# A change to a kernel

A Trainium2 kernel in raw Bass. Each change is traced through the code before it is run; then its result is given, and at the end why.

## The inputs

The reference program's inputs, by name, type and shape:

~~~text
L0_attn_x: float32 [8, 256, 128]
L0_attn_Wq: float32 [128, 1024]
L0_attn_Wk: float32 [128, 1024]
L0_attn_Wv: float32 [128, 256]
L0_attn_Wo: float32 [256, 128]
L0_attn_Wg: float32 [128, 8]
L0_attn_bg: float32 [8]
L0_attn_Wog: float32 [128, 256]
L0_ffn_weight: float32 [128, 128]
L0_ffn_bias: float32 [128]
L1_attn_q_w: float32 [128, 128]
L1_attn_q_b: float32 [128]
L1_attn_k_w: float32 [128, 128]
L1_attn_k_b: float32 [128]
L1_attn_v_w: float32 [128, 128]
L1_attn_v_b: float32 [128]
L1_attn_o_w: float32 [128, 128]
L1_attn_o_b: float32 [128]
L1_ffn_router_w: float32 [128, 16]
L1_ffn_wg_r: float32 [16, 128, 32]
L1_ffn_wu_r: float32 [16, 128, 32]
L1_ffn_wd_r: float32 [16, 32, 128]
L1_ffn_wg_s: float32 [2, 128, 64]
L1_ffn_wu_s: float32 [2, 128, 64]
L1_ffn_wd_s: float32 [2, 64, 128]
~~~

## The kernel

This version passes the check below. Parts that the changes do not touch are left out, as marked.

~~~python
from contextlib import ExitStack
import concourse.bass as bass
from concourse import mybir
ALU = mybir.AluOpType
ACT = mybir.ActivationFunctionType
AX = mybir.AxisListType
F32 = mybir.dt.float32
BF16 = mybir.dt.bfloat16
U32 = mybir.dt.uint32
RMAX = bass.bass_isa.ReduceOp.max
P = 128
B, S, D = 8, 256, 128
C = S // P
H, DV = 8, 32
# ... lines 15 to 17 left out
NH, HD = 16, 8
QG = 4
NE, ME = 16, 32
# ... lines 21 to 26 stand in the diff
    import numpy as np
    beta, thr = np.float32(0.95), np.float32(1.0)
    def spikes(cur):
# ... lines 30 to 46 left out
def wait_apart(eng, semaphore, value, met):
    value = value if isinstance(value, int) else eng.to_reg(value)
    eng.wait_ge(*met)
    eng.wait_ge(semaphore, value)
class Chain:
    def __init__(self, eng, sem, index, per):
        self.eng, self.sem, self.index, self.per, self.k = eng, sem, index, per, 0
    def link(self, ins):
        self.k += 1
        ins.then_inc(self.sem, 1)
    def meet(self):
        self.eng.wait_ge(self.sem, self.index * self.per + self.k)
    def __call__(self, ins, met=None):
        self.link(ins)
        value = self.index * self.per + self.k
        if met is None:
            self.eng.wait_ge(self.sem, value)
        else:
            wait_apart(self.eng, self.sem, value, met)
    def end(self):
        assert self.k == self.per, f"{self.k} links, {self.per} counted on"
def fused_layers(nc, a, out):
    x_dram = a["x"].rearrange("b (c p) d -> b p c d", p=P)
    out_dram = out.rearrange("b (c p) d -> b p c d", p=P)
    with ExitStack() as ctx:
        def sb(name, shape, dt=F32):
            return ctx.enter_context(nc.sbuf_tensor(name, shape, dt))
# ... lines 74 to 84 left out
        vb_r, ob_r = rows[:, H + D:H + 2 * D], rows[:, H + 2 * D:H + 3 * D]
        ident, later, upto = cst[:, 0:P], cst[:, P:2 * P], cst[:, 2 * P:3 * P]
        gmask = cst[:, 3 * P:3 * P + 4]
        rev = cst[:, 3 * P + 4:3 * P + 4 + NE]
        head_of = cst[:, 3 * P + 4 + NE:3 * P + 4 + NE + H]
        esel = cst[0:3 * NE, 3 * P + 4 + NE + H:]
        identb = sb("identb", [P, P], BF16)
# ... lines 92 to 94 left out
        wfT = sb("wfT", [P, D], BF16)
        half = sb("half", [P, 2])
        xa = sb("xa", [P, B * C, D])
# ... lines 98 to 100 left out
        lp = sb("lp", [P, B * C, P], BF16)
# ... lines 102 to 105 left out
        wq_t = sb("wq_t", [P, 2, D])
        q8 = sb("q8", [P, B * C, D], BF16)
        xs = sb("xs", [P, 2, C, D]); xT = sb("xT", [P, 2, S])
# ... lines 109 to 114 left out
        rs = sb("rs", [P, C, D]); bn = sb("bn", [P, C, 6]); mv = sb("mv", [P, C, 2]); rstd = sb("rstd", [P, 2, C])
        qy = sb("qy", [P, C, D]); q8T = sb("q8T", [P, S], BF16)
        fb = sb("fb", [P, C, D], BF16)
        x2T = sb("x2T", [P, S]); cur = sb("cur", [P, 3, S])
        n1 = sb("n1", [P, 3, S], BF16); n2 = sb("n2", [P, 3, S], BF16)
        qn = sb("qn", [P, 2, S], BF16); kn = sb("kn", [P, S], BF16); km = sb("km", [P, 2, QG, S], BF16)
        va = sb("va", [P, 2, C, NH, 32])
        ee = sb("ee", [P, 2, 4, C, S])
        tq = sb("tq", [P, QG, C * 4, 32]); rd = sb("rd", [P, QG, C * 4]); on = sb("on", [P, C * 4, QG, HD])
        aT = sb("aT", [P, S])
        arA = sb("arA", [P, C, D]); abn = sb("abn", [P, C, 6]); amv = sb("amv", [P, C, 2]); ars = sb("ars", [P, 2, C])
# ... lines 126 to 132 stand in the diff
        yo = sb("yo", [P, 2, C, D])
        bank = [ctx.enter_context(nc.psum_tensor(f"bank{i}", [P, 512], F32)) for i in range(8)]
        two = [bank[0], bank[2]]
        wqk_in = sem("wqk_in"); w_in = sem("w_in"); w2_in = sem("w2_in"); c_in = sem("c_in"); cst_in = sem("cst_in")
        x0_in = [sem("x0_in_first"), sem("x0_in_second")]; x0T_ps = sem("x0T_ps"); x0T_sb = sem("x0T_sb"); z_ps = sem("z_ps"); z_sb = sem("z_sb")
        am_ps = sem("am_ps"); am_sb = sem("am_sb"); gate = sem("gate"); la_sb = sem("la_sb"); setup = sem("setup")
        half_sb = sem("half_sb")
# ... lines 140 to 148 left out
        q8_sb = sem("q8_sb"); q8T_ps = sem("q8T_ps"); q8T_sb = sem("q8T_sb"); f_ps = sem("f_ps"); f_rd = sem("f_rd")
        x2_sb = sem("x2_sb"); x2T_ps = sem("x2T_ps"); x2T_sb = sem("x2T_sb"); qk_ps = sem("qk_ps"); qk_sb = sem("qk_sb")
        vv_ps = sem("vv_ps"); vv_sb = sem("vv_sb"); qk_n = sem("qk_n"); km_sb = sem("km_sb"); va_sb = sem("va_sb"); xo_sb = sem("xo_sb")
        sc_ps = sem("sc_ps"); e_sb = sem("e_sb"); pv_ps = sem("pv_ps"); tr_sb = sem("tr_sb"); aT_sb = sem("aT_sb")
        w_ps = sem("w_ps"); w_rd = sem("w_rd"); x3_sb = sem("x3_sb"); x3T_ps = sem("x3T_ps"); x3T_sb = sem("x3T_sb")
        lg_ps = sem("lg_ps"); lg_rd = sem("lg_rd"); lge = sem("lge"); cmb_sb = sem("cmb_sb"); cT_ps = sem("cT_ps")
        cT_sb = sem("cT_sb"); cB_ps = sem("cB_ps"); cB_sb = sem("cB_sb"); up_ps = sem("up_ps"); th_sb = sem("th_sb")
        hb_sb = sem("hb_sb"); hc_sb = sem("hc_sb"); dn_ps = sem("dn_ps"); dn_rd = sem("dn_rd"); yo_sb = sem("yo_sb")
        out_done = sem("out_done"); yo_free = sem("yo_free")
        amv_sb = sem("amv_sb"); ars_sb = sem("ars_sb"); cmv_sb = sem("cmv_sb"); crs_sb = sem("crs_sb")
        dmv_sb = sem("dmv_sb"); drs_sb = sem("drs_sb")
        k_q = sem("k_q"); k_a = sem("k_a"); k_lif = sem("k_lif"); k_n = sem("k_n"); k_c = sem("k_c")
        k_top = sem("k_top"); k_up = sem("k_up"); k_d = sem("k_d")
        c3_sb = sem("c3_sb"); k_c3 = sem("k_c3"); k_pa = sem("k_pa"); k_pc = sem("k_pc"); k_pd = sem("k_pd"); k_fin = sem("k_fin")
        def xg(k):
            return gT[:, 0].rearrange("p h t -> p (h t)")[:, k * B * C * D // 2:(k + 1) * B * C * D // 2].rearrange("p (n d) -> p n d", d=D)
# ... lines 165 to 171 left out
        def steps(eng, body):
# ... lines 173 to 176 left out
                body(m * 2, 0)
                body(m * 2 + 1, 1)
            for i in range(B - 2, B + 2):
                body(i, i % 2)
# ... lines 181 to 187 stand in the diff
            return True, True, True, True
        @block.sync
        def _(sp):
            sp.dma_start(cst[:], a["cst"]).then_inc(cst_in, 16)
            for k in range(2):
                sp.dma_start(xg(k), x_dram[k * B // 2:(k + 1) * B // 2].rearrange("b p c d -> p (b c) d")).then_inc(x0_in[k], 16)
                if k == 0:
                    sp.dma_start(wvg[:], a["wvg"]).then_inc(c_in, 16)
            sp.dma_start(rows[:], a["rows"]).then_inc(c_in, 16)
            for dst, name in ((wqkvo, "wqkvo"), (cols, "cols"), (wr, "wr"), (wup, "wup"), (wdn, "wdn")):
                sp.dma_start(dst[:], a[name]).then_inc(w2_in, 16)
            def load(b, par, p1, p2):
                if p2:
                    sp.wait_ge(r1_sb, b - 1)
                sp.dma_start(xs[:, par], x_dram[bass.ds(b, 1)].rearrange("a p c d -> p (a c) d")).then_inc(x_in[par], 16)
            batches(sp, load)
            def store(b, par, p1, p2):
                sp.wait_ge(yo_sb, b + 1)
                sp.dma_start(out_dram[bass.ds(b, 1)].rearrange("a p c d -> p (a c) d"), yo[:, par]).then_inc(out_done, 16)
# ... lines 207 to 211 left out
        def _(pe):
# ... lines 213 to 228 left out
            pe.wait_ge(c_in, 32)
# ... lines 230 to 360 left out
            def score(i, par, g):
                if g == 0:
                    pe.wait_ge(km_sb, i + 1)
                for half_ in range(2):
                    n = i * 8 + 2 * g + half_ - 1
                    if not (isinstance(n, int) and n < 1):
                        pe.wait_ge(e_sb, n)
                    score_half(i, par, g, half_)
            def values(i, par, g):
                if g == 0:
                    pe.wait_ge(va_sb, i + 1)
                pe.wait_ge(e_sb, i * 8 + 2 * g + 2)
                if g == 2:
                    pe.wait_ge(tr_sb, i * 2 + 1)
                if g == 0 and not (isinstance(i, int) and i < 1):
                    pe.wait_ge(tr_sb, i * 2)
                for c in range(C):
                    for q in range(4):
                        ins = nc.tensor.matmul(bank[4][32 * q:32 * q + 32, (g % 2) * S:(g % 2 + 1) * S],
                                               va[:, par, c, 4 * q + g, :], ee[:, g % 2, q, c, :],
                                               start=(c == 0), stop=(c == C - 1), skip_group_check=True)
                ins.then_inc(pv_ps, 1)
            def step(i, par):
                ahead, core, behind, experts = parts(i)
                aa, cc, mm = i + 1, i - 1, i - 2
                def up(k):
                    bk = up_bank(i, k)
                    for n in range(2):
                        ins = nc.tensor.matmul(bank[bk][:, n * S:(n + 1) * S], wup[:, k, n, :], x3T[:, par, :], start=True, stop=True)
                    ins.then_inc(up_ps, 1)
                def spread(k):
                    for n in range(2):
                        ins = nc.tensor.matmul(bank[6][:, n * S:(n + 1) * S], eselb[:, (2 * k + n) * P:(2 * k + n + 1) * P],
                                               cT[:], start=True, stop=True)
                    ins.then_inc(cB_ps, 1)
                if core:
# ... lines 397 to 404 stand in the diff
                    else:
                        pe.wait_ge(q8_sb, 3)
                        pe.wait_ge(vv_sb, aa)
                    if behind and not (isinstance(i, int) and i < 2):
                        pe.wait_ge(lg_rd, cc)
                    bt = bank[5][:, 0:P].bitcast(BF16)
                    for c in range(C):
# ... lines 412 to 439 stand in the diff
                        pe.wait_ge(f_rd, aa + 1)
                    else:
                        pe.wait_ge(vv_sb, B)
                        pe.wait_ge(lg_rd, cc)
                    for c in range(C):
                        ins = nc.tensor.matmul(bank[5][:, c * P:(c + 1) * P], aT[:, c * P:(c + 1) * P], wqkvo[:, 3, :],
# ... lines 446 to 456 stand in the diff
                        pe.wait_ge(w_rd, cc + 1)
                    for c in range(C):
                        ins = nc.tensor.transpose(bank[5][:, c * P:(c + 1) * P], arA[:, c, :], ident)
                    ins.then_inc(x2T_ps, 1)
                if core:
                    score(i, par, 2)
                if ahead:
                    pe.wait_ge(x2T_sb, aa + 1)
                    for n in range(2):
                        ins = nc.tensor.matmul(bank[5][:, n * S:(n + 1) * S], wqkvo[:, n, :], x2T[:], start=True, stop=True)
                    ins.then_inc(qk_ps, 1)
# ... lines 468 to 484 stand in the diff
                    if ahead:
                        pe.wait_ge(vv_sb, aa + 1)
                    for c in range(C):
                        ins = nc.tensor.transpose(bank[5][:, c * P:(c + 1) * P], crA[:, 1 - par, c, :], ident)
# ... lines 489 to 495 stand in the diff
                    for c in range(C):
                        ins = nc.tensor.matmul(bank[5][:, c * NE:(c + 1) * NE], x3T[:, 1 - par, c * P:(c + 1) * P], wr[:],
# ... lines 498 to 504 stand in the diff
                                pe.wait_ge(hc_sb, mm * (NBLK - 1) + k)
                            src = hc if k else hb
                            ins = nc.tensor.matmul(bank[6][:, c * P:(c + 1) * P], src[:, k, c * P:(c + 1) * P], wdn[:, k, :],
                                                   start=(k == 0), stop=(k == NBLK - 1))
# ... lines 509 to 511 left out
        def _(act):
# ... lines 513 to 533 left out
            nc.scalar.activation(lz[:, 2], lz[:, 1], ACT.Exp, scale=-1.0).then_inc(act_one, 1)
# ... lines 535 to 541 left out
            def attn(b, par, p1, p2):
# ... lines 543 to 570 left out
                nc.scalar.activation(el[:], bank[7][:, 0:256].rearrange("p (g t) -> p g t", g=G2), ACT.Exp).then_inc(we_sb, 1)
# ... lines 572 to 577 left out
            def exps(i, par, g):
                n = i * 4 + g - 1
                if not (isinstance(n, int) and n < 1):
                    act.wait_ge(pv_ps, n)
                for h_ in range(2):
                    act.wait_ge(sc_ps, i * 8 + 2 * g + h_ + 1)
                    for q in (2 * h_, 2 * h_ + 1):
                        ins = nc.scalar.activation(ee[:, g % 2, q], bank[q][:, :].rearrange("p (c t) -> p c t", c=C),
                                                   ACT.Exp, scale=1.0 / (STEPS * STEPS * float(HD) ** 0.5))
                    ins.then_inc(e_sb, 1)
            def step(i, par):
                ahead, core, behind, experts = parts(i)
                aa, cc, mm = i + 1, i - 1, i - 2
                def tanh(k, bk):
                    act.wait_ge(up_ps, mm * NBLK + k + 1)
                    if k >= 2:
                        act.wait_ge(hb_sb, mm * NBLK + k - 1)
                    nc.scalar.activation(th[:, k % 2], bank[bk][:, 0:S], ACT.Tanh, scale=0.5).then_inc(th_sb, 1)
                def spread(k):
                    act.wait_ge(cB_ps, mm * 2 + k + 1)
                    nc.scalar.activation(cB[:, 2 * k:2 * k + 2], bank[6][:, :].rearrange("p (n t) -> p n t", n=2),
                                         ACT.Copy).then_inc(cB_sb, 1)
                if core:
                    exps(i, par, 0)
                if experts:
                    tanh(0, up_bank(i, 0))
                if ahead:
                    act.wait_ge(q8T_ps, aa + 1)
                    if not (isinstance(i, int) and i < 0):
# ... lines 607 to 621 stand in the diff
                        act.wait_ge(vv_ps, aa)
                    nc.scalar.activation(x2T[:], bank[5][:, 0:S], ACT.Copy).then_inc(x2T_sb, 1)
                if core:
                    exps(i, par, 2)
                if ahead:
                    act.wait_ge(qk_ps, aa + 1)
                    if not (isinstance(i, int) and i < 0):
                        act.wait_ge(qk_n, aa)
                    for n in range(2):
# ... lines 631 to 636 stand in the diff
                    act.wait_ge(x3T_ps, cc + 1)
                    nc.scalar.activation(x3T[:, 1 - par], bank[5][:, 0:S], ACT.Copy).then_inc(x3T_sb, 1)
                if core:
                    exps(i, par, 3)
                if ahead:
                    act.wait_ge(qk_n, aa + 1)
                    if not (isinstance(aa, int) and aa < 2):
                        act.wait_ge(pv_ps, aa * 4 - 4)
                    for g in range(QG):
# ... lines 646 to 653 stand in the diff
            nc.gpsimd.memset(half[:], -0.5).then_inc(half_sb, 1)
            nc.gpsimd.memset(va[:], 0.0).then_inc(half_sb, 1)
            gp.wait_ge(half_sb, 2)
            nc.gpsimd.memset(va[:, :, :, :, HD:HD + 1], float(STEPS)).then_inc(half_sb, 1)
            gp.wait_ge(half_sb, 3)
            def take_xT(b, par, p1, p2):
                if p2:
                    wait_apart(gp, s_ps, b * 2 - 2, (half_sb, 3))
                nc.gpsimd.tensor_copy(xT[:, par, :], xTa[:, bass.ds(b, 1), :].rearrange("p a t -> p (a t)")).then_inc(xT_sb, 1)
            gp.wait_ge(x0T_sb, 1)
            take_xT(0, 0, False, False)
            gp.wait_ge(wmax, 1)
            nc.gpsimd.partition_all_reduce(sw[:, 1:2], sw[:, 0:1], P, RMAX).then_inc(wmax_all, 1)
            gp.wait_ge(la_sb, 1)
            def rsqrt(var, tmp, dst, chain, done):
                chain(nc.gpsimd.tensor_scalar(tmp, var, EPS, None, ALU.add))
                nc.gpsimd.tensor_tensor(dst, tmp, half[:, 0:C], ALU.pow).then_inc(done, 1)
            def norm1(b):
                wait_apart(gp, mv_sb, b + 1, (half_sb, 3))
                ch = Chain(gp, c_pow, b, 1)
                rsqrt(mv[:, :, 1], rstd[:, 0], rstd[:, 1], ch, rstd_sb)
                ch.end()
            def attn(b, par, p1, p2):
                if p1:
                    take_xT(b, par, p1, p2)
                    gp.wait_ge(we_ps, b)
                nc.gpsimd.tensor_copy(laB[:].rearrange("p (h v) -> p h v", h=H),
                                      la[:, bass.ds(b * 2 + 1, 1), :].rearrange("p a h -> p (a h)").unsqueeze(2)
                                      .to_broadcast([P, H, DV])).then_inc(laB_sb, 1)
                if p1:
                    norm1(b - 1)
                gp.wait_ge(we_sb, b + 1)
                gp.wait_ge(v_sb, b + 1)
                if p1:
                    gp.wait_ge(st_ps, b)
                nc.gpsimd.tensor_tensor(vw[:].rearrange("p (h v) -> p h v", h=H),
                                        vs[:, par, 0, :].rearrange("p (h v) -> p h v", h=H),
                                        wv[:].unsqueeze(2).to_broadcast([P, H, DV]), ALU.mult).then_inc(vw_sb, 1)
            batches(gp, attn)
            norm1(B - 1)
            gp.wait_ge(xmax, 1)
            nc.gpsimd.partition_all_reduce(sx[:, 1:2], sx[:, 0:1], P, RMAX).then_inc(xmax_all, 1)
            def step(i, par):
                ahead, core, behind, experts = parts(i)
                aa, cc, mm = i + 1, i - 1, i - 2
                def weigh(k):
# ... lines 700 to 728 stand in the diff
                    ch(nc.gpsimd.tensor_scalar(drs[:, 0], dmv[:, :, 1], EPS, None, ALU.add))
                    ch(nc.gpsimd.tensor_tensor(drs[:, 1], drs[:, 0], half[:, 0:C], ALU.pow), met=(half_sb, 3))
                    ch.end()
                    wait_apart(gp, yo_free, mm + 1, (half_sb, 3))
                    for c in range(C):
                        ins = nc.gpsimd.tensor_scalar(yo[:, par, c:c + 1, :], drA[:, c:c + 1, :], dmv[:, c, 0:1], drs[:, 1, c:c + 1],
                                                      ALU.subtract, ALU.mult)
                    ins.then_inc(yo_sb, 1)
            steps(gp, step)
        @block.vector
        def _(dve):
            V = nc.vector
            def quantize(ch, src, scale, y, m, dst):
                ch(V.tensor_scalar(y, src, scale, FP8_MAX, ALU.mult, ALU.min))
                ch(V.tensor_scalar(m.bitcast(U32), y.bitcast(U32), 0x7F800000, None, ALU.bitwise_and))
                ch(V.tensor_scalar(m, m, 2.0 ** -6, 1.5 * 2.0 ** 20, ALU.max, ALU.mult))
                ch(V.scalar_tensor_tensor(y, y, -FP8_MAX, m, ALU.max, ALU.add))
                return V.tensor_tensor(dst, y, m, ALU.subtract)
            def scale_of(ch, s):
                ch(V.tensor_scalar(s[:, 0:1], s[:, 1:2], 1e-12, None, ALU.max))
                ch(V.reciprocal(s[:, 1:2], s[:, 0:1]))
                ch(V.tensor_scalar(s[:, 2:3], s[:, 1:2], FP8_MAX, FP8_MAX, ALU.mult, ALU.min))
                ch(V.reciprocal(s[:, 3:4], s[:, 2:3]))
            one = Chain(dve, dve_one, 0, 100)
            dve.wait_ge(cst_in, 16)
            V.tensor_copy(eselb[:], esel)
            V.tensor_scalar(shut[:], later, -1e30, None, ALU.mult)
            V.tensor_copy(oneh[:], head_of.unsqueeze(2).to_broadcast([P, H, P]))
            V.tensor_copy(identb[:], ident).then_inc(setup, 1)
            one(V.memset(lp[:], 0.0))
            dve.wait_ge(c_in, 32)
            dve.wait_ge(z_ps, 1)
            V.tensor_tensor(lz[:, 0], bank[7][:, 0:B * C * H].rearrange("p (n h) -> p n h", h=H),
                            bg_r.unsqueeze(1).to_broadcast([P, B * C, H]), ALU.add).then_inc(z_sb, 1)
            dve.wait_ge(w_in, 16 * 3)
            one(V.tensor_scalar(wo[:], wo[:], 0.5, None, ALU.mult))
            V.tensor_reduce(sw[:, 0:1], ffw[:], AX.X, ALU.max, apply_absolute_value=True).then_inc(wmax, 1)
            dve.wait_ge(gate, 1)
            V.scalar_tensor_tensor(la[:], lz[:, 3], -1.0, lz[:, 1], ALU.mult, ALU.subtract).then_inc(la_sb, 1)
# ... lines 768 to 773 left out
            V.tensor_copy(lp[:, :, 2 * H:3 * H], cum[:, 1]).then_inc(lp_sb, 1)
# ... lines 775 to 777 left out
            V.tensor_scalar(lnT[:, B:2 * B, :], bt, -1.0, None, ALU.mult).then_inc(lpT2_sb, 1)
# ... lines 779 to 783 left out
            V.tensor_scalar(wdn[:, 0, :], wdn[:, 0, :], 0.5, None, ALU.mult).then_inc(wf_sb, 1)
            def stats(ch, r, bnb, mvb, mv_done):
                for c in range(C):
                    ins = V.bn_stats(bnb[:, c, :], r[:, c, :])
                ch(ins, met=(c_in, 32))
                for c in range(C):
                    ins = V.bn_aggr(mvb[:, c, :], bnb[:, c, :])
                ins.then_inc(mv_done, 1)
# ... lines 792 to 796 left out
            def gate_out(b):
# ... lines 798 to 806 left out
                V.scalar_tensor_tensor(oT[:, :, P:S], ogt[:, :, P:S], 1.0, t1[:], ALU.add, ALU.mult).then_inc(oT_sb, 1)
# ... lines 808 to 816 left out
            def normal(b, ch):
                ch(scaled(rs, mv, rstd, rstd_sb, b, lambda c: xa[:, bass.ds(b * 2 + c, 1), :]))
                ch.link(V.tensor_reduce(amax[:, bass.ds(b, 1)], xa[:, bass.ds(b * 2, 2), :], AX.XY, ALU.max,
                                        apply_absolute_value=True))
                ch.end()
            def attn(b, par, p1, p2):
# ... lines 823 to 825 left out
                for c in range(C):
                    dve.wait_ge(s_ps, b * 2 + c + 1)
                    dve.wait_ge(d_sb, b * 2 + c + 1)
                    for k in range(2):
                        ins = V.tensor_tensor(pp[:, c, 4 * k:4 * k + 4, :], bank[k][:, :].rearrange("p (h t) -> p h t", h=4),
                                              dd[:, c, 4 * k:4 * k + 4, :], ALU.mult)
# ... lines 832 to 838 left out
            V.tensor_reduce(sx[:, 0:1], amax[:, 0:B], AX.X, ALU.max).then_inc(xmax, 1)
            dve.wait_ge(xmax_all, 1)
            scale_of(one, sx)
            one(V.tensor_tensor(scl[:], sx[:, 3:4], sw[:, 3:4], ALU.mult))
            dve.wait_ge(half_sb, 3)
            thr = lif_thresholds()
            def quant(n, b0, b1):
                y, m = (gT[:, k].rearrange("p h t -> p (h t)")[:, 0:(b1 - b0) * S].rearrange("p (c d) -> p c d", d=D)
                        for k in range(2))
# ... lines 848 to 863 stand in the diff
                scaled(qy, amv, ars, ars_sb, aa, lambda c: arA[:, c:c + 1, :]).then_inc(x2_sb, 1)
                ch.end()
            def take_v(aa):
                dve.wait_ge(vv_ps, aa + 1)
                V.tensor_tensor(cur[:, 2, :].rearrange("p (c d) -> p c d", c=C),
                                bank[5][:, 0:S].rearrange("p (c d) -> p c d", c=C),
                                vb_r.unsqueeze(1).to_broadcast([P, C, D]), ALU.add).then_inc(vv_sb, 1)
            def over(n, lo, hi):
                to, before = (n1, n2) if n % 2 == 0 else (n2, n1)
                if n == 0:
                    return V.tensor_scalar(to[:, lo:hi], cur[:, lo:hi], thr[0], None, ALU.is_gt)
                return V.scalar_tensor_tensor(to[:, lo:hi], cur[:, lo:hi], thr[n], before[:, lo:hi], ALU.is_gt, ALU.add)
            def spikes_qk(aa, par):
                if not (isinstance(aa, int) and aa < 2):
                    dve.wait_ge(sc_ps, aa * 8 - 8)
                if not (isinstance(aa, int) and aa < 1):
                    dve.wait_ge(km_sb, aa)
                V.scalar_tensor_tensor(qn[:, par], cur[:, 0], thr[3], n1[:, 0], ALU.is_gt, ALU.add)
                V.scalar_tensor_tensor(kn[:], cur[:, 1], thr[3], n1[:, 1], ALU.is_gt, ALU.add).then_inc(qk_n, 1)
            def spikes_v(aa, par):
                if not (isinstance(aa, int) and aa < 2):
                    dve.wait_ge(pv_ps, aa * 4 - 4)
                V.scalar_tensor_tensor(va[:, par, :, :, 0:HD], cur[:, 2].rearrange("p (c h d) -> p c h d", c=C, h=NH), thr[3],
                                       n1[:, 2].rearrange("p (c h d) -> p c h d", c=C, h=NH), ALU.is_gt, ALU.add)\
                    .then_inc(va_sb, 1)
            def turn(i, pair):
                dve.wait_ge(pv_ps, i * 4 + 2 * pair + 2)
# ... lines 891 to 904 stand in the diff
                V.tensor_tensor(cr[:], bank[5][:, 0:S].rearrange("p (c d) -> p c d", c=C), xa[:, bass.ds(cc * 2, 2), :], ALU.add)\
                    .then_inc(w_rd, 1)
                dve.wait_ge(w_rd, cc + 1)
                ch = Chain(dve, k_c, cc, 1)
                stats(ch, cr, cbn, cmv, cmv_sb)
# ... lines 910 to 947 stand in the diff
                    .then_inc(k_d, 1)
# ... lines 949 to 984 stand in the diff
                    quant(2, 2, B)
                if core:
                    turn(i, 0)
                if ahead:
                    dve.wait_ge(qk_sb, aa + 1)
                    lif = Chain(dve, k_lif, aa, 6)
                    lif.link(over(0, 0, 2))
                if experts:
                    gated(mm, 3, up_bank(i, 3))
                if ahead:
                    if experts:
                        take_v(aa)
                    lif.meet()
                    lif.link(over(1, 0, 2))
                if experts:
                    hidden(mm, 3, up_bank(i, 3))
# ... lines 1001 to 1029 stand in the diff
def kernel(**inputs):
    import numpy as np
    import concourse.bacc as bacc
    from concourse.bass_utils import run_bass_kernel_spmd
    w = {k: np.asarray(v) for k, v in inputs.items()}
    heads = lambda m: m.reshape(D, H, P).transpose(2, 1, 0)
    wide = lambda m: m.transpose(1, 0, 2).reshape(D, -1)
    blocks = lambda m: m.reshape(-1, P, D).transpose(1, 0, 2)
    gates = np.concatenate([wide(w["L1_ffn_wg_s"]), wide(w["L1_ffn_wg_r"])], 1).reshape(D, NBLK, 1, P)
    ups = np.concatenate([wide(w["L1_ffn_wu_s"]), wide(w["L1_ffn_wu_r"])], 1).reshape(D, NBLK, 1, P)
    p = np.arange(P)
    esel = np.zeros((P, NBLK - 1, EPB, ME), np.float32)
    for row in range(3 * NE):
        e = row % NE
        esel[row, e // EPB, e % EPB, :] = 1.0
    cst = np.concatenate([
        np.eye(P), p[:, None] > p[None, :], p[:, None] <= p[None, :],
        (p[:, None] // HD) % QG == np.arange(QG)[None, :],
        np.broadcast_to(np.arange(NE, 0, -1)[None, :], (P, NE)),
        (p[:, None] % H == np.arange(H)[None, :]) & (p[:, None] < 3 * H),
        esel.reshape(P, -1)], 1).astype(np.float32)
    arrays = {
        "x": w["L0_attn_x"],
        "cst": cst,
        "rows": np.broadcast_to(np.concatenate([w["L0_attn_bg"], w["L0_ffn_bias"], w["L1_attn_v_b"], w["L1_attn_o_b"]])[None, :],
                                (P, H + 3 * D)),
        "cols": np.stack([w["L1_attn_q_b"], w["L1_attn_k_b"]], 1),
        "wqT": heads(w["L0_attn_Wq"]), "wkT": heads(w["L0_attn_Wk"]),
# ... lines 1058 to 1073 left out
~~~

## The check

Each version is built for the chip and then run in the instruction-level simulator with its race detector on. The run must end, and the outputs must be finite and agree with the reference within bounds. A version can fail by a data race, a semaphore race, a deadlock, NaN or inf, wrong values, a read of memory that it has not written, or a refusal by the build. The simulator fills memory that was never written with NaN and refuses most reads of bytes that still belong to an earlier tile. The race detector takes semaphore waits and drains, with what follows from them, as order. Queue order serves between TensorE's matmuls and transposes, except in the row-tile case below; on another engine it does not order a compute instruction's write after an earlier compute instruction's read, whatever the distance. It also counts as data races, when nothing orders them, two engines on one PSUM bank and 32-partition quadrant, reads included; two matmuls from different row tiles of one tiling mode into one bank and quadrant; and two Pool instructions in which different Q7 cores both read or both write the same 16 partitions, the cores being counted from each operand's start partition. A wait on an engine's compute instruction covers its earlier compute instructions. Most reads of SBUF or PSUM bytes last written under another tensor's name are refused, padding included.

## Change 1, to the kernel above

~~~diff
--- before.py
+++ after.py
@@ -21,6 +21,7 @@
 NBLK = 5
 EPB = P // ME
 EPS = 1e-5
+FLT_MAX = 3.4028234663852886e38
 FP8_MAX = 448.0
 STEPS = 4
 def lif_thresholds():
@@ -126,7 +127,8 @@
         crA = sb("crA", [P, 2, C, D]); cbn = sb("cbn", [P, C, 6]); cmv = sb("cmv", [P, C, 2]); crs = sb("crs", [P, 2, C])
         drA = sb("drA", [P, C, D]); dbn = sb("dbn", [P, C, 6]); dmv = sb("dmv", [P, C, 2]); drs = sb("drs", [P, 2, C])
         x3T = sb("x3T", [P, 2, S]); cr = sb("cr", [P, C, D])
-        lg = sb("lg", [P, 8, C, NE]); ls = sb("ls", [P, 8, C]); comb = sb("comb", [P, C, NE])
+        lg = sb("lg", [P, 5, C, NE]); ls = sb("ls", [P, 4, C]); m8 = sb("m8", [P, C, 8]); two8 = sb("two8", [P, C, 8])
+        comb = sb("comb", [P, C, NE])
         comb3 = sb("comb3", [P, C, 3, NE], BF16); crest = sb("crest", [P, C, NE])
         cT = sb("cT", [3 * NE, S], BF16); cB = sb("cB", [P, NBLK - 1, S])
         th = sb("th", [P, 2, S]); ha = sb("ha", [P, 2, S]); hb = sb("hb", [P, NBLK, S]); hc = sb("hc", [P, NBLK, S])
@@ -181,7 +183,7 @@
         def loads(b, par):
             return b * 8 - 8 * par + 16
         def up_bank(i, k):
-            return (7, 0, 1, 2, 3)[k] if isinstance(i, int) and i >= B else (7, 7, 7, 6, 7)[k]
+            return (7, 0, 1, 2, 3)[k] if isinstance(i, int) and i >= B else (7, 6, 7, 7, 6)[k]
         def parts(i):
             if isinstance(i, int):
                 return tuple(0 <= n < B for n in (i + 1, i, i - 1, i - 2))
@@ -397,8 +399,6 @@
                     score(i, par, 0)
                 if experts:
                     up(0)
-                if behind:
-                    values(cc, 1 - par, 3)
                 if ahead:
                     if isinstance(i, int) and i <= 0:
                         pe.wait_ge(q8_sb, i + 2)
@@ -412,28 +412,34 @@
                         ins = nc.tensor.transpose(bt[:, c * P:(c + 1) * P],
                                                   q8[:, bass.ds(aa * 2 + c, 1), :].rearrange("p a d -> p (a d)"), identb[:])
                     ins.then_inc(q8T_ps, 1)
+                if behind:
+                    values(cc, 1 - par, 3)
                 if experts:
                     wait_apart(pe, dn_rd, mm + 1, (c_in, 32))
-                    pe.wait_ge(c3_sb, mm + 1)
-                    ct = bank[6][:, 0:P].bitcast(BF16)
-                    for c in range(C):
-                        ins = nc.tensor.transpose(ct[0:3 * NE, c * P:(c + 1) * P], comb3[:, c].rearrange("p k e -> p (k e)"), identb[:])
-                    ins.then_inc(cT_ps, 1)
+                    up(1)
                 if ahead:
                     pe.wait_ge(q8T_sb, aa + 1)
                     for c in range(C):
                         ins = nc.tensor.matmul(bank[5][:, c * P:(c + 1) * P], q8T[:, c * P:(c + 1) * P], wfT[:],
                                                start=True, stop=True)
                     ins.then_inc(f_ps, 1)
-                if experts:
-                    pe.wait_ge(cT_sb, mm + 1)
-                    spread(0)
-                    if up_bank(i, 1) == 7:
-                        pe.wait_ge(hb_sb, mm * NBLK + 1)
-                    up(1)
                 if core:
                     score(i, par, 1)
                     values(i, par, 0)
+                if experts:
+                    if up_bank(i, 2) == up_bank(i, 0):
+                        pe.wait_ge(hb_sb, mm * NBLK + 1)
+                    up(2)
+                    if not ahead:
+                        up(3)
+                        up(4)
+                    wait_apart(pe, c3_sb, mm + 1, (c_in, 32))
+                    if up_bank(i, 1) == 6:
+                        pe.wait_ge(hb_sb, mm * NBLK + 2)
+                    ct = bank[6][:, 0:P].bitcast(BF16)
+                    for c in range(C):
+                        ins = nc.tensor.transpose(ct[0:3 * NE, c * P:(c + 1) * P], comb3[:, c].rearrange("p k e -> p (k e)"), identb[:])
+                    ins.then_inc(cT_ps, 1)
                 if behind:
                     pe.wait_ge(aT_sb, cc + 1)
                     if ahead:
@@ -446,11 +452,8 @@
                                                start=True, stop=True)
                     ins.then_inc(w_ps, 1)
                 if experts:
-                    pe.wait_ge(cB_sb, mm * 2 + 1)
-                    spread(1)
-                    if up_bank(i, 2) == 7:
-                        pe.wait_ge(hb_sb, mm * NBLK + 2)
-                    up(2)
+                    pe.wait_ge(cT_sb, mm + 1)
+                    spread(0)
                 if ahead:
                     pe.wait_ge(x2_sb, aa + 1)
                     if behind:
@@ -468,17 +471,19 @@
                 if core:
                     values(i, par, 1)
                 if experts:
-                    pe.wait_ge(cB_sb, mm * 2 + 2)
-                    up(3)
+                    pe.wait_ge(cB_sb, mm * 2 + 1)
+                    spread(1)
+                    if ahead:
+                        pe.wait_ge(hb_sb, mm * NBLK + 3)
+                        up(3)
                 if ahead:
                     pe.wait_ge(qk_sb, aa + 1)
                     for c in range(C):
                         ins = nc.tensor.matmul(bank[5][:, c * P:(c + 1) * P], x2T[:, c * P:(c + 1) * P], wqkvo[:, 2, :],
                                                start=True, stop=True)
                     ins.then_inc(vv_ps, 1)
-                if experts:
-                    if up_bank(i, 4) == 7:
-                        pe.wait_ge(hb_sb, mm * NBLK + 3)
+                if experts and ahead:
+                    pe.wait_ge(cB_sb, mm * 2 + 2)
                     up(4)
                 if behind:
                     pe.wait_ge(x3_sb, cc + 1)
@@ -489,7 +494,6 @@
                     ins.then_inc(x3T_ps, 1)
                 if core:
                     score(i, par, 3)
-                if core:
                     values(i, par, 2)
                 if behind:
                     pe.wait_ge(x3T_sb, cc + 1)
@@ -498,7 +502,8 @@
                                                start=True, stop=True)
                     ins.then_inc(lg_ps, 1)
                 if experts:
-                    pe.wait_ge(hb_sb, mm * NBLK + 4)
+                    pe.wait_ge(hb_sb, mm * NBLK + 5)
+                    pe.wait_ge(cB_sb, mm * 2 + 2)
                     for c in range(C):
                         for k in range(NBLK):
                             if c == 0 and k:
@@ -607,15 +612,17 @@
                         act.wait_ge(f_ps, aa)
                     nc.scalar.activation(q8T[:], bank[5][:, 0:P].bitcast(BF16), ACT.Copy).then_inc(q8T_sb, 1)
                 if experts:
+                    tanh(1, up_bank(i, 1))
+                if core:
+                    exps(i, par, 1)
+                if experts:
+                    tanh(2, up_bank(i, 2))
+                    if not ahead:
+                        tanh(3, up_bank(i, 3))
+                        tanh(4, up_bank(i, 4))
                     act.wait_ge(cT_ps, mm + 1)
                     nc.scalar.activation(cT[:], bank[6][0:3 * NE, 0:P].bitcast(BF16), ACT.Copy).then_inc(cT_sb, 1)
                     spread(0)
-                    tanh(1, up_bank(i, 1))
-                if core:
-                    exps(i, par, 1)
-                if experts:
-                    spread(1)
-                    tanh(2, up_bank(i, 2))
                 if ahead:
                     act.wait_ge(x2T_ps, aa + 1)
                     if not (isinstance(i, int) and i < 0):
@@ -631,6 +638,8 @@
                         ins = nc.scalar.activation(cur[:, n, :], bank[5][:, n * S:(n + 1) * S], ACT.Identity, bias=cols[:, n:n + 1])
                     ins.then_inc(qk_sb, 1)
                 if experts:
+                    spread(1)
+                if experts and ahead:
                     tanh(3, up_bank(i, 3))
                     tanh(4, up_bank(i, 4))
                 if behind:
@@ -646,8 +655,8 @@
                         ins = nc.scalar.activation(km[:, 1 - par, g], kn[:], ACT.Copy, scale=gmask[:, g:g + 1])
                     ins.then_inc(km_sb, 1)
                 if behind:
-                    act.wait_ge(lg_rd, cc + 1)
-                    nc.scalar.activation(lg[:, 1], lg[:, 0], ACT.Exp).then_inc(lge, 1)
+                    act.wait_ge(k_top, cc * 6 + 2)
+                    nc.scalar.activation(lg[:, 2], lg[:, 1], ACT.Exp).then_inc(lge, 1)
             steps(act, step)
         @block.gpsimd
         def _(gp):
@@ -700,29 +709,29 @@
                     gp.wait_ge(hb_sb, mm * NBLK + k + 1)
                     gp.wait_ge(cB_sb, mm * 2 + (k - 1) // 2 + 1)
                     nc.gpsimd.tensor_tensor(hc[:, k], hb[:, k], cB[:, k - 1], ALU.mult).then_inc(hc_sb, 1)
-                if ahead:
-                    wait_apart(gp, amv_sb, aa + 1, (half_sb, 3))
-                    rsqrt(amv[:, :, 1], ars[:, 0], ars[:, 1], Chain(gp, k_pa, aa, 1), ars_sb)
-                if experts:
-                    weigh(1)
-                if ahead:
-                    wait_apart(gp, x2_sb, aa + 1, (half_sb, 3))
-                    nc.gpsimd.tensor_tensor(xa[:, bass.ds(aa * 2, 2), :], arA[:], ob_r.unsqueeze(1).to_broadcast([P, C, D]),
-                                            ALU.add).then_inc(xo_sb, 1)
-                if behind:
-                    wait_apart(gp, cmv_sb, cc + 1, (half_sb, 3))
-                    rsqrt(cmv[:, :, 1], crs[:, 0], crs[:, 1], Chain(gp, k_pc, cc, 1), crs_sb)
-                if experts:
-                    for k in range(2, NBLK):
-                        weigh(k)
-                if behind:
-                    wait_apart(gp, cmb_sb, cc + 1, (half_sb, 3))
-                    ch = Chain(gp, k_c3, cc, 3)
+                if experts:
+                    wait_apart(gp, cmb_sb, mm + 1, (half_sb, 3))
+                    ch = Chain(gp, k_c3, mm, 3)
                     ch(nc.gpsimd.tensor_copy(comb3[:, :, 0], comb[:]))
                     ch(nc.gpsimd.tensor_tensor(crest[:], comb[:], comb3[:, :, 0], ALU.subtract), met=(half_sb, 3))
                     ch(nc.gpsimd.tensor_copy(comb3[:, :, 1], crest[:]))
                     nc.gpsimd.tensor_tensor(comb3[:, :, 2], crest[:], comb3[:, :, 1], ALU.subtract).then_inc(c3_sb, 1)
                     ch.end()
+                if ahead:
+                    wait_apart(gp, amv_sb, aa + 1, (half_sb, 3))
+                    rsqrt(amv[:, :, 1], ars[:, 0], ars[:, 1], Chain(gp, k_pa, aa, 1), ars_sb)
+                if experts:
+                    weigh(1)
+                if ahead:
+                    wait_apart(gp, x2_sb, aa + 1, (half_sb, 3))
+                    nc.gpsimd.tensor_tensor(xa[:, bass.ds(aa * 2, 2), :], arA[:], ob_r.unsqueeze(1).to_broadcast([P, C, D]),
+                                            ALU.add).then_inc(xo_sb, 1)
+                if behind:
+                    wait_apart(gp, cmv_sb, cc + 1, (half_sb, 3))
+                    rsqrt(cmv[:, :, 1], crs[:, 0], crs[:, 1], Chain(gp, k_pc, cc, 1), crs_sb)
+                if experts:
+                    for k in range(2, NBLK):
+                        weigh(k)
                 if experts:
                     wait_apart(gp, dmv_sb, mm + 1, (half_sb, 3))
                     ch = Chain(gp, k_pd, mm, 2)
@@ -848,16 +857,11 @@
                 ch = Chain(dve, k_q, n, 4)
                 quantize(ch, xa[:, b0 * C:b1 * C, :], sx[:, 2:3], y, m, q8[:, b0 * C:b1 * C, :]).then_inc(q8_sb, 1)
                 ch.end()
-            def ffn_a(aa):
+            def take_ffn(aa):
                 dve.wait_ge(f_ps, aa + 1)
                 V.scalar_tensor_tensor(fb[:], bank[5][:, 0:S].rearrange("p (c d) -> p c d", c=C), scl[:, 0:1],
                                        fb_r.unsqueeze(1).to_broadcast([P, C, D]), ALU.mult, ALU.add).then_inc(f_rd, 1)
-                dve.wait_ge(f_rd, aa + 1)
-                ch = Chain(dve, k_a, aa, 2)
-                ch(V.tensor_tensor(qy[:], fb[:], xa[:, bass.ds(aa * 2, 2), :], ALU.add))
-                stats(ch, qy, abn, amv, amv_sb)
-                return ch
-            def ffn_b(aa, ch):
+            def ffn_end(aa, ch):
                 if not (isinstance(aa, int) and aa < 1):
                     dve.wait_ge(x2T_ps, aa)
                     dve.wait_ge(xo_sb, aa)
@@ -891,14 +895,6 @@
                 if not (isinstance(i, int) and i < 1):
                     dve.wait_ge(aT_sb, i)
                 V.transpose(tq[:, 2 * pair:2 * pair + 2].rearrange("p g b r -> p (g b r)"), bank[4][:, :]).then_inc(tr_sb, 1)
-            def attend(cc):
-                dve.wait_ge(tr_sb, cc * 2 + 2)
-                ch = Chain(dve, k_n, cc, 2)
-                ch(V.reciprocal(rd[:], tq[:, :, :, HD]))
-                ch(V.tensor_tensor(on[:].rearrange("p b g d -> p g b d"), tq[:, :, :, 0:HD],
-                                   rd[:].unsqueeze(3).to_broadcast([P, QG, C * 4, HD]), ALU.mult))
-                V.transpose(aT[:], on[:].rearrange("p b g d -> p (b g d)")).then_inc(aT_sb, 1)
-                ch.end()
             def project_a(cc):
                 dve.wait_ge(w_ps, cc + 1)
                 dve.wait_ge(xo_sb, cc + 1)
@@ -910,38 +906,35 @@
                 ch.end()
             def project_b(cc, par):
                 scaled(cr, cmv, crs, crs_sb, cc, lambda c: crA[:, par, c:c + 1, :]).then_inc(x3_sb, 1)
-            def logits(cc):
+            def per_token(t):
+                return t.unsqueeze(2).to_broadcast([P, C, NE])
+            def route_begin(cc):
                 dve.wait_ge(lg_ps, cc + 1)
-                ch = Chain(dve, k_top, cc, 12)
-                lp = bank[5][:, 0:C * NE].rearrange("p (c e) -> p c e", c=C)
-                ch(V.tensor_reduce(ls[:, 0], lp, AX.X, ALU.max))
-                V.tensor_tensor(lg[:, 0], lp, ls[:, 0].unsqueeze(2).to_broadcast([P, C, NE]), ALU.subtract).then_inc(lg_rd, 1)
-                dve.wait_ge(lg_rd, cc + 1)
-                return ch
-            def top2(cc, ch):
-                bc = lambda t: t.unsqueeze(2).to_broadcast([P, C, NE])
-                rv = rev.unsqueeze(1).to_broadcast([P, C, NE])
-                d, e, k1, s1, d2, k2, s2, es = (lg[:, n] for n in range(8))
-                ch(V.scalar_tensor_tensor(k1, d, 0.0, rv, ALU.is_equal, ALU.mult))
-                ch(V.tensor_reduce(ls[:, 1], k1, AX.X, ALU.max))
-                ch(V.tensor_tensor(s1, k1, bc(ls[:, 1]), ALU.is_equal))
-                ch(V.scalar_tensor_tensor(d2, s1, -1e30, d, ALU.mult, ALU.add))
-                ch(V.tensor_reduce(ls[:, 2], d2, AX.X, ALU.max))
-                ch(V.tensor_tensor(s2, d2, bc(ls[:, 2]), ALU.is_equal))
-                ch(V.tensor_tensor(k2, s2, rv, ALU.mult))
-                ch(V.tensor_reduce(ls[:, 3], k2, AX.X, ALU.max))
-                ch(V.tensor_tensor(s2, k2, bc(ls[:, 3]), ALU.is_equal))
-                ch(V.tensor_tensor(k1, s1, s2, ALU.add))
+                V.tensor_copy(lg[:, 0], bank[5][:, 0:C * NE].rearrange("p (c e) -> p c e", c=C)).then_inc(lg_rd, 1)
+            def route_largest(cc):
+                wait_apart(dve, lg_rd, cc + 1, (c_in, 32))
+                for c in range(C):
+                    ins = V.max(m8[:, c, :], lg[:, 0, c, :])
+                return ins
+            def route_less():
+                V.tensor_copy(two8[:, :, 0:2], m8[:, :, 0:2])
+                return V.tensor_tensor(lg[:, 1], lg[:, 0], per_token(m8[:, :, 0]), ALU.subtract)
+            def route_mark():
+                for c in range(C):
+                    ins = V.match_replace(lg[:, 4, c, :], two8[:, c, :], lg[:, 0, c, :], FLT_MAX)
+                return ins
+            def route_pick(cc):
                 dve.wait_ge(lge, cc + 1)
-                V.tensor_reduce(ls[:, 4], e, AX.X, ALU.add)
-                ch(V.tensor_tensor(es, e, k1, ALU.mult))
-                ch.end()
-                ch = Chain(dve, k_up, cc, 3)
-                ch(V.tensor_reduce(ls[:, 5], es, AX.X, ALU.add))
-                ch(V.scalar_tensor_tensor(ls[:, 6], ls[:, 4], 1e-9, ls[:, 5], ALU.mult, ALU.add))
-                ch(V.reciprocal(ls[:, 7], ls[:, 6]))
-                V.scalar_tensor_tensor(comb[:], es, 0.5, bc(ls[:, 7]), ALU.mult, ALU.mult).then_inc(cmb_sb, 1)
-                ch.end()
+                V.tensor_reduce(ls[:, 0], lg[:, 2], AX.X, ALU.add)
+                return V.scalar_tensor_tensor(lg[:, 3], lg[:, 4], FLT_MAX, lg[:, 2], ALU.is_ge, ALU.mult)
+            def route_sum():
+                return V.tensor_reduce(ls[:, 1], lg[:, 3], AX.X, ALU.add)
+            def route_norm():
+                return V.scalar_tensor_tensor(ls[:, 2], ls[:, 0], 1e-9, ls[:, 1], ALU.mult, ALU.add)
+            def route_inverse():
+                return V.reciprocal(ls[:, 3], ls[:, 2])
+            def route_weights():
+                V.scalar_tensor_tensor(comb[:], lg[:, 3], 0.5, per_token(ls[:, 3]), ALU.mult, ALU.mult).then_inc(cmb_sb, 1)
             def gated(cc, k, bk):
                 dve.wait_ge(th_sb, cc * NBLK + k + 1)
                 V.scalar_tensor_tensor(ha[:, k % 2], th[:, k % 2], 1.0, bank[bk][:, 0:S], ALU.add, ALU.mult)\
@@ -949,36 +942,69 @@
             def hidden(cc, k, bk):
                 dve.wait_ge(k_d, cc * NBLK + k + 1)
                 V.tensor_tensor(hb[:, k], ha[:, k % 2], bank[bk][:, S:2 * S], ALU.mult).then_inc(hb_sb, 1)
-            def finish_a(mm, par):
+            def expert_sum(mm, par):
                 dve.wait_ge(dn_ps, mm + 1)
                 if not (isinstance(mm, int) and mm < 1):
                     dve.wait_ge(yo_sb, mm)
                 V.tensor_tensor(drA[:], bank[6][:, 0:S].rearrange("p (c d) -> p c d", c=C), crA[:, par], ALU.add).then_inc(dn_rd, 1)
-                dve.wait_ge(dn_rd, mm + 2)
-                ch = Chain(dve, k_fin, mm, 1)
-                stats(ch, drA, dbn, dmv, dmv_sb)
-                ch.end()
+            def means(r, bnb):
+                for c in range(C):
+                    ins = V.bn_stats(bnb[:, c, :], r[:, c, :])
+                return ins
+            def variances(mvb, bnb, mv_done):
+                for c in range(C):
+                    ins = V.bn_aggr(mvb[:, c, :], bnb[:, c, :])
+                ins.then_inc(mv_done, 1)
             def step(i, par):
                 ahead, core, behind, experts = parts(i)
                 aa, cc, mm = i + 1, i - 1, i - 2
                 if experts:
+                    route = Chain(dve, k_up, mm, 1)
                     gated(mm, 0, up_bank(i, 0))
+                    dve.wait_ge(k_top, mm * 6 + 6)
+                    route.link(route_inverse())
                     hidden(mm, 0, up_bank(i, 0))
+                    route.meet()
+                    route_weights()
+                    route.end()
                 if behind:
                     turn(cc, 1)
-                    attend(cc)
-                if ahead:
-                    links = ffn_a(aa)
                 if experts:
                     gated(mm, 1, up_bank(i, 1))
+                if behind:
+                    heads = Chain(dve, k_n, cc, 2)
+                    dve.wait_ge(tr_sb, cc * 2 + 2)
+                    heads.link(V.reciprocal(rd[:], tq[:, :, :, HD]))
+                if experts:
                     hidden(mm, 1, up_bank(i, 1))
-                if ahead:
-                    ffn_b(aa, links)
+                if behind:
+                    heads.meet()
+                    heads.link(V.tensor_tensor(on[:].rearrange("p b g d -> p g b d"), tq[:, :, :, 0:HD],
+                                               rd[:].unsqueeze(3).to_broadcast([P, QG, C * 4, HD]), ALU.mult))
+                if ahead:
+                    take_ffn(aa)
+                if behind:
+                    heads.meet()
+                    V.transpose(aT[:], on[:].rearrange("p b g d -> p (b g d)")).then_inc(aT_sb, 1)
+                    heads.end()
+                if ahead:
+                    links = Chain(dve, k_a, aa, 2)
+                    dve.wait_ge(f_rd, aa + 1)
+                    links.link(V.tensor_tensor(qy[:], fb[:], xa[:, bass.ds(aa * 2, 2), :], ALU.add))
+                if experts:
+                    gated(mm, 2, up_bank(i, 2))
+                if ahead:
+                    links.meet()
+                    links.link(means(qy, abn))
+                if experts:
+                    hidden(mm, 2, up_bank(i, 2))
+                if ahead:
+                    wait_apart(dve, k_a, aa * 2 + 2, (c_in, 32))
+                    variances(amv, abn, amv_sb)
                 if behind:
                     project_a(cc)
-                if experts:
-                    gated(mm, 2, up_bank(i, 2))
-                    hidden(mm, 2, up_bank(i, 2))
+                if ahead:
+                    ffn_end(aa, links)
                 if behind:
                     project_b(cc, 1 - par)
                 if isinstance(i, int) and i == 0:
@@ -1001,29 +1027,62 @@
                 if ahead:
                     lif.meet()
                     lif.link(over(2, 0, 2))
+                if experts:
+                    gated(mm, 4, up_bank(i, 4))
+                if ahead:
                     lif.meet()
                     spikes_qk(aa, 1 - par)
                     if not experts:
                         take_v(aa)
                 if experts:
-                    gated(mm, 4, up_bank(i, 4))
+                    hidden(mm, 4, up_bank(i, 4))
                 if ahead:
                     dve.wait_ge(vv_sb, aa + 1)
                     lif.link(over(0, 2, 3))
-                if experts:
-                    hidden(mm, 4, up_bank(i, 4))
+                if behind:
+                    route = Chain(dve, k_top, cc, 6)
+                    route_begin(cc)
                 if ahead:
                     lif.meet()
-                    lif(over(1, 2, 3))
-                    lif(over(2, 2, 3))
+                    lif.link(over(1, 2, 3))
+                if behind:
+                    route.link(route_largest(cc))
+                if ahead:
+                    lif.meet()
+                    lif.link(over(2, 2, 3))
+                if behind:
+                    route.meet()
+                    route.link(route_less())
+                if ahead:
+                    lif.meet()
                     spikes_v(aa, 1 - par)
                     lif.end()
                 if behind:
-                    top2(cc, logits(cc))
-                if experts:
-                    finish_a(mm, par)
+                    wait_apart(dve, k_top, cc * 6 + 2, (c_in, 32))
+                    route.link(route_mark())
+                if experts:
+                    expert_sum(mm, par)
+                    final = Chain(dve, k_fin, mm, 1)
+                if behind:
+                    route.meet()
+                    route.link(route_pick(cc))
+                if experts:
+                    dve.wait_ge(dn_rd, mm + 2)
+                    final.link(means(drA, dbn))
+                if behind:
+                    route.meet()
+                    route.link(route_sum())
+                if experts:
+                    wait_apart(dve, k_fin, mm + 1, (c_in, 32))
+                    variances(dmv, dbn, dmv_sb)
+                    final.end()
+                if behind:
+                    route.meet()
+                    route.link(route_norm())
+                    route.end()
                 if isinstance(i, int) and i < 0:
                     quant(1, 1, 2)
+            V.memset(two8[:], -FLT_MAX)
             dve.sem_inc(dn_rd, 1)
             quant(0, 0, 1)
             steps(dve, step)
~~~

### Trace

1. The hunks in order:
- `FLT_MAX` is new.
- `lg` shrinks to 5 planes and `ls` to 4; `m8` and `two8` are new SBUF tensors.
- `up_bank` becomes `(7, 6, 7, 7, 6)` for `i < B`; the tail keeps `(7, 0, 1, 2, 3)`.
- PE: `values(cc, 1 - par, 3)` moves after the q8 transposes. `up(1)` goes before the f matmul, and `up(2)` with the comb3 transpose goes after `values(i, par, 0)`. `spread(0)`, `spread(1)`, `up(3)` and `up(4)` move, with new `hb_sb`/`cB_sb` waits, and `if not ahead` issues `up(3)` and `up(4)` early. The down matmul waits on `hb_sb` +5 and `cB_sb` +2.
- ACT: the tanh order follows, and the Exp reads `lg[:, 1]` after `k_top`.
- Pool: the comb3 chain moves to the next step's start, counted by `mm`.
- DVE: top-2 uses `V.max` and `V.match_replace`, interleaved in six `k_top` links, with one `k_up` link in the next step; `attend`, `ffn_a` and `finish_a` are split up. `two8` gets a memset.

2. Space: `lg` drops 3*2*16*4 = 384 B and `ls` drops 32 B per partition; `m8` and `two8` add 64 B each. SBUF use falls.

3. Is `two8` fully written before `match_replace` reads it? `V.memset(two8[:], -FLT_MAX)` covers all 8 columns, and `route_less` writes 0:2. The first `match_replace` follows `wait_apart(dve, k_top, cc * 6 + 2, (c_in, 32))`, a wait on a later DVE instruction, which covers both writes. `m8` is written for both c by `V.max` before `route.meet()`. `lg[:, 4]` is written whole by `route_mark` before `route_pick`.

4. Does `k_top` count right? The links are largest, less, mark, pick, sum and norm: six, matching `Chain(dve, k_top, cc, 6)`. For cc = 0 the Exp waits for 2, set once `route_less` has written `lg[:, 1]`. The next step's `dve.wait_ge(k_top, mm * 6 + 6)` has mm equal to the earlier cc, hence 6, which is norm. The `k_up` chain has one link and `per` 1. Counts agree.

5. Can `route_pick` overwrite `lg[:, 3]` while the previous `route_weights` still reads it? `route_weights` signals `cmb_sb`; Pool waits on it and gives `c3_sb`; PE waits on that before the ct transpose and later gives `dn_ps`; `expert_sum` waits on `dn_ps` before `route_pick`. That path orders the pair. `comb` itself is rewritten a step later, behind the same path.

6. Bank 6 and bank 7 in a middle step, say i = 4, mm = 2, ahead true:
- `up(0)` goes to 7 and `up(1)` to 6, the latter after `dn_rd` 3, so the previous sum has been read.
- `up(2)` goes to 7 after `hb_sb` 11, when hidden 0 is done.
- The ct transpose goes to 6 after `hb_sb` 12, when hidden 1 is done.
- `spread(0)` goes to 6 after `cT_sb` 3, and `spread(1)` after `cB_sb` 5.
- `up(3)` goes to 7 after `hb_sb` 13, and `up(4)` to 6 after `cB_sb` 6.
- The down matmul goes to 6 after `hb_sb` 15.
Each reuse of a bank follows its last reader here.

7. Is there a cycle in that middle step? ACT runs tanh 0, the q8T copy, tanh 1, `exps` 1, tanh 2, cT, spread 0. The q8T copy needs `q8T_ps`, issued before `values(cc, ..., 3)`, and `exps` 1 needs that `values`. DVE hidden 0 and hidden 1 need `th_sb` and precede `take_ffn`, whose f matmul waits only for `q8T_sb`. PE's `c3_sb` wait needs `cmb_sb`, signalled by DVE after hidden 0. Pool's `weigh(1)` needs spread 0, which follows the output projection on PE; that projection needs `aT_sb`, given by DVE before gated 2. Pool's `ars` work comes before `weigh(1)`, so `ffn_end` is not caught. No cycle appears.

8. Now the static steps: `for i in range(B - 2, B + 2)` gives 6, 7, 8, 9 with B = 8. What is `parts(7)`? `0 <= n < B` over (8, 7, 6, 5) gives ahead False and core, behind and experts True. So `not ahead` begins at i = 7, while `up_bank` switches only at `i >= B`, that is at 8. Do the two conditions disagree at 7?

9. At i = 7, mm = 5, `up_bank(7, k)` is (7, 6, 7, 7, 6). PE runs:
- `up(0)` into 7 and `up(1)` into 6.
- `pe.wait_ge(hb_sb, mm * NBLK + 1)`, i.e. 26, then `up(2)` into 7.
- `if not ahead:`, then `up(3)` into 7 and `up(4)` into 6, with nothing between.
The printed body of `up` is two matmuls and `ins.then_inc(up_ps, 1)`, without a wait. The first wait after them is `wait_apart(pe, c3_sb, ...)`, and `hb_sb` 27 comes later still.

10. Who reads bank 7 then? ACT `tanh(2, 7)` waits for `up_ps` 28 and reads `bank[7][:, 0:S]`; DVE `gated` and `hidden` 2 read both halves. Does anything make `up(3)` wait for these reads? The nearest wait before it is `hb_sb` 26, which covers hidden 0. So `up(3)` writes bank 7 unordered with the readers of `up(2)`. Likewise `up(4)` writes bank 6, and `hb_sb` 26 says nothing of hidden 1, which reads `up(1)`'s upper half in bank 6 and signals 27. TensorE queue order orders the two matmuls, not their readers on other engines. The Trainium skill's PSUM page also makes a TensorE write and a ScalarE or VectorE read of one bank and quadrant a collision.

11. Does the run reach i = 7 without hanging? Steps -1 to 6 hold the ordering of steps 6 and 7. At i = 7 ACT's `tanh(3)` waits for `hb_sb` 27 and `tanh(4)` for 28. DVE reaches hidden 1 and hidden 2 before `project_a`, so both are met. At i = 8 and 9 the banks 7, 0, 1, 2, 3 are distinct and core is false, so early `up` calls are safe there.

12. Weighing: the new routing, its counts and the middle-step bank hand-offs close. The certain fault is at step 7, where `up(3)` and `up(4)` overwrite banks 7 and 6 with no wait on the readers of `up(2)` and `up(1)`. The values would also be wrong if the overwrite came first, but the detector should report the unordered accesses. The forecast is a data race on PSUM.

Verdict before the run: it fails with a data race (chance of passing: 4 in 100).

### Result

The version failed with a data race.

~~~text
PsumBankConflict: PSUM bank conflict (core 0): PE WRITE(bank6) and the earlier Activation READ(bank6) both use PSUM bank 6, partitions 0-31, and nothing orders them: the earlier instruction is Activation instruction #355 and engine PE is only synchronized with Activation instructions through #354.
Prior Instruction I-2425 : ACT Activation wait:S[up_ps]>=27 out=[dt.float32@th_set+256:[[512, 128], [1, 256]]] in=[dt.float32@bank6_set:[[512, 128], [1, 256]], 0, 0.5, 0] func=ActivationFunctionType.Tanh  update:S[th_sb]++1
Current Instruction I-1627 :  PE Matmult out=[dt.float32@bank6_set:[[512, 128], [1, 256]]] in=[dt.float32@x3T_set+256:[[512, 128], [1, 256]], dt.float32@wup_set+1024:[[1280, 128], [1, 128]]] start_tensor_calc=True stop_tensor_calc=True tile_size=(128, 128) tile_position=(0, 0) 
~~~

## Trying a fix

Step 10 found this: `up_ps` 27 is `tanh(1)` at i = 7, and `wup` offset 1024 is `up(4)`, into bank 6. Testing `core` instead, on PE and ACT alike, defers both `up` calls behind the existing `hb_sb` and `cB_sb` waits until banks differ.

~~~diff
--- before.py
+++ after.py
@@ -431,5 +431,5 @@
                         pe.wait_ge(hb_sb, mm * NBLK + 1)
                     up(2)
-                    if not ahead:
+                    if not core:
                         up(3)
                         up(4)
@@ -474,5 +474,5 @@
                     pe.wait_ge(cB_sb, mm * 2 + 1)
                     spread(1)
-                    if ahead:
+                    if core:
                         pe.wait_ge(hb_sb, mm * NBLK + 3)
                         up(3)
@@ -483,5 +483,5 @@
                                                start=True, stop=True)
                     ins.then_inc(vv_ps, 1)
-                if experts and ahead:
+                if experts and core:
                     pe.wait_ge(cB_sb, mm * 2 + 2)
                     up(4)
@@ -618,5 +618,5 @@
                 if experts:
                     tanh(2, up_bank(i, 2))
-                    if not ahead:
+                    if not core:
                         tanh(3, up_bank(i, 3))
                         tanh(4, up_bank(i, 4))
@@ -640,5 +640,5 @@
                 if experts:
                     spread(1)
-                if experts and ahead:
+                if experts and core:
                     tanh(3, up_bank(i, 3))
                     tanh(4, up_bank(i, 4))
~~~

At i = 7 `core` holds, so PE and ACT both follow the middle-step order: `up(3)` waits for `hb_sb` 28 and `up(4)` for `cB_sb` 12. Steps 8 and 9 keep the early calls on distinct banks. Counts and space are unchanged. PE and ACT switch together, so no cycle arises at step 7. The remaining risk is a fault that this one hid in the last steps or in the routing values. Chance of passing: 85 in 100.

The patched version passed the check.

The run confirms that the race is gone with `core` on PE and ACT and that the new step-7 order ends with right values; the patched version was not run on a chip. It cures the fault through `hb_sb` 28 and `cB_sb` 12, and gives up the early issue of `up(3)` and `up(4)` at step 7. No run tested the bank 7 half alone.

## Why change 1 failed

The rule is that a TensorE write and another engine's read of one bank and quadrant need an order between them. It is in the check and on the Trainium skill's PSUM page, which reports an error and wrong reads on trn2. TensorE queue order gives no such order.

Before the change `up(3)` waited for `cB_sb` at `mm * 2 + 2`, and `up(4)` in bank 7 for `hb_sb` at `mm * NBLK + 3`. At step 7 `if not ahead:` went round their successors. `up(4)` could also replace unread `up(1)` results. A chip would be exposed to both; not run.

The trace in hindsight. Steps 8 to 10 decided it: `ahead` turns False at 7 while `up_bank` switches at 8, and `hb_sb` 26 protects neither bank. Step 10 named hidden 1 as bank 6's unprotected reader; the message caught ACT's earlier read of the same block, ordered by the same missing 27. The bank 7 pair of step 10, `up(3)` against the readers of `up(2)`, was not reported and rests on the printed lines; the patched version orders it by `hb_sb` 28. Recounted: 26, 27 and 28 for mm = 5; 11, 12, 13 and 15 for mm = 2; 384 bytes. The routing and middle-step orderings, which the patched version keeps, passed the check there.

To carry over. When one condition picks an early issue path and another picks the PSUM banks, run the boundary iteration where they differ, and for each bank written again find the wait that covers every reader of its former contents.
